# A change to a kernel

A Trainium2 kernel in raw Bass. Each change is traced through the code before it is run; then its result is given, and at the end why.

## The inputs

From the reference program:

~~~python
kernel_name = 'mk_gnn_ffn_d1_gnn_r32_3e41f7'
~~~

The reference program's inputs, by name, type and shape:

~~~text
x: float32 [50000, 256]
src: int32 [50000]
dst: int32 [50000]
L0_gnn_W1: float32 [256, 256]
L0_gnn_b1: float32 [256]
L0_gnn_W2: float32 [256, 256]
L0_gnn_b2: float32 [256]
L0_ffn_W_fx: float32 [256, 512]
L0_ffn_b_fx: float32 [512]
L0_ffn_W_x: float32 [256, 512]
L0_ffn_b_x: float32 [512]
L0_ffn_W_slice: float32 [64, 64]
L0_ffn_b_slice: float32 [64]
L0_ffn_W_q: float32 [64, 64]
L0_ffn_W_k: float32 [64, 64]
L0_ffn_W_v: float32 [64, 64]
L0_ffn_W_out: float32 [512, 256]
L0_ffn_b_out: float32 [256]
L0_ffn_temperature: float32 [1, 8, 1, 1]
~~~

## The kernel

This version passes the check below. Parts that the changes do not touch are left out, as marked.

~~~python
from contextlib import ExitStack
import concourse.bass as bass
from concourse import mybir
F32 = mybir.dt.float32
F32R = mybir.dt.float32r
BF16 = mybir.dt.bfloat16
I32 = mybir.dt.int32
ACT = mybir.ActivationFunctionType
ALU = mybir.AluOpType
AX = mybir.AxisListType
P = 128
D = 256
KD = D // P
SLOTS = 4
GROUP = P * SLOTS
HEADS = 8
HD = 64
SL = 64
HS = HEADS * SL
CH = HS // P
# ... lines 21 to 26 stand in the diff
    step = GROUP * 2
    return (n + step - 1) // step * step
def wait(engine, semaphore, value):
    if isinstance(value, int) and value <= 0:
        return
    engine.wait_ge(semaphore, value)
def carry(engine, passed):
    engine.sem_inc(passed, 1)
def loop(engine, m, group):
    for b in range(RING):
        group(0, b)
    if m.iters > 3:
        with engine.Fori(1, m.iters - 2) as it:
            for b in range(RING):
                group(it, b)
    for it in range(max(1, m.iters - 2), m.iters):
        for b in range(RING if it < m.iters - 1 else m.last):
# ... lines 44 to 46 left out
def ring_wait(engine, semaphores, it, b, increment, uses_back=0):
    wait(engine, semaphores[b], increment * (it + 1 - uses_back))
def shifted_group(m, it, b, by):
    if isinstance(it, int) and RING * it + b + by >= m.ng:
        return None
    return it + (b + by) // RING, (b + by) % RING
def edge_group(dram, g):
    view = dram[0:dram.shape[0] // GROUP * GROUP, :].rearrange("(g j p) d -> g p j d", p=P, j=SLOTS)
    return view[bass.ds(g, 1), :, :, :].rearrange("g p j d -> p (g j) d")
def grouped(dram, width):
    return dram[0:dram.shape[0] // GROUP * GROUP, :].rearrange(
        "(g p j) d -> g p (j d)", p=P, j=SLOTS)
def one_group(view, g, width):
    return view[bass.ds(g, 1), :, :].rearrange("g p (j d) -> p (g j) d", d=width)
# ... lines 61 to 70 left out
def count_degrees(nc, m):
# ... lines 72 to 75 left out
    with ExitStack() as ctx:
        sb = lambda n, s, d=F32: ctx.enter_context(nc.sbuf_tensor(n, s, d))
        sem = lambda n: ctx.enter_context(nc.semaphore(n))
# ... lines 79 to 92 left out
        before, ones = sb("before", [P, P]), sb("ones", [P, P])
# ... lines 94 to 96 left out
        dst_in, prev_in, rows_in, zeroed = sem("dst_in"), sem("prev_in"), sem("rows_in"), sem("zeroed")
# ... lines 98 to 104 left out
        def _(sp):
            sp.dma_start(m.dst_i[:, :], m.dst_cols).then_inc(dst_in, 16)
            sp.dma_start(prev_i[:, :], m.prev_cols).then_inc(prev_in, 16)
            sp.dma_start(m.src_i[:, :], m.src_cols).then_inc(rows_in, 16)
            sp.dma_start(m.b1[:, :], m.b1_dram.partition_broadcast(P)).then_inc(rows_in, 16)
            sp.dma_start(m.b2[:, :], m.b2_dram.partition_broadcast(P)).then_inc(rows_in, 16)
            sp.dma_start(m.b_out[:, :], m.b_out_dram.partition_broadcast(P)).then_inc(rows_in, 16)
            sp.wait_ge(zeroed, 1)
            for table in m.table:
                sp.dma_start(table[m.np:m.np + GROUP, :].rearrange("(p j) d -> p (j d)", j=SLOTS),
                             zeros[:, :]).then_inc(rows_in, 16)
            sp.wait_ge(rows_in, 96)
        @block.gpsimd
        def _(pool):
# ... lines 119 to 143 left out
            def group(it, b):
# ... lines 145 to 151 left out
                pool.tensor_copy(lo_now[:, b % 2, :], lo_f[:, bass.ds(g * SLOTS, SLOTS)]).then_inc(lo_copied, 1)
# ... lines 153 to 160 left out
        def _(dve):
# ... lines 162 to 174 left out
            dve.tensor_scalar(hi_f[:, :], hi_i[:, :], float(-(nt // 2)), None, ALU.add).then_inc(digits, 1)
            dve.wait_ge(digits, 2)
            dve.wait_ge(consts, 2)
            def group(it, b):
                g = RING * it + b
                for j in range(SLOTS):
                    t = g * SLOTS + j
                    wait(dve, counted, t - ring_tiles + 1)
                    dve.tensor_scalar(hot_hi[:, b * SLOTS + j, :], iota_hi[:, :], hi_f[:, bass.ds(t, 1)], None,
# ... lines 184 to 189 left out
            def link(done):
                links[0] += 1
                done.then_inc(linked, 1)
# ... lines 193 to 198 left out
            dve.tensor_scalar(degree[:, :], counts[:, :], 1.0, 1e-12, ALU.add, ALU.max).then_inc(degree_ok, 1)
# ... lines 200 to 250 left out
def transform(nc, m, conv):
# ... lines 252 to 254 left out
    with ExitStack() as ctx:
        sb = lambda n, s, d=F32: ctx.enter_context(nc.sbuf_tensor(f"{n}{conv}", s, d))
        new_semaphore = cleared_semaphores(nc, ctx)
        sem = lambda n: new_semaphore(f"{n}{conv}")
# ... lines 259 to 266 left out
        mean_var = sb("mean_var", [P, 2, SLOTS, 2])
# ... lines 268 to 274 left out
        if conv == 0:
            base = sb("base_now", [P, RING, SLOTS, D])
            scale, shift = sb("scale", [P, RING, SLOTS]), sb("shift", [P, RING, SLOTS])
            scale_ok, scaled, base_ok = sem("scale_ok"), sem("scaled"), sem("base_ok")
            base_stored = [sem(f"base_stored{b}_") for b in range(RING)]
        else:
            row_now = sb("row_now", [P, RING, SLOTS], I32)
            squares = sb("squares", [P, D])
            found_in = [sem(f"found_in{b}_") for b in range(RING)]
            row_ok, made_safe, squared = sem("row_ok"), sem("made_safe"), sem("squared")
        w_in, w_split = sem("w_in"), sem("w_split")
        rows_in = [sem(f"rows_in{b}_") for b in range(RING)]
        stored = [sem(f"stored{b}_") for b in range(RING)]
        stats_ok, mean_ok, var_ok, cent_ok = sem("stats_ok"), sem("mean_ok"), sem("var_ok"), sem("cent_ok")
# ... lines 289 to 296 left out
        def _(sp):
            sp.dma_start(w[:, :, :], weights.rearrange("(k p) n -> p k n", p=P)).then_inc(w_in, 16)
            ahead = RING + conv
            def load(g, b):
# ... lines 301 to 304 left out
                sp.dma_start(rows[:, b, :, :], one_group(source, g, D)).then_inc(rows_in[b], 16)
# ... lines 306 to 323 left out
        def _(dve):
# ... lines 325 to 329 left out
            def rest_of(it, b, h):
# ... lines 331 to 333 left out
                dve.tensor_tensor(lo[:, k, :, :, :], turned[:, k, :, :, :], hi[:, k, :, :, :].bitcast(F32),
                                  ALU.subtract).then_inc(lo_ok, 1)
            def row_factor(it, b):
                g, c = RING * it + b, b % 2
                wait(dve, out_ok, 2 * (g - 3))
                dve.tensor_tensor(factor[:, b, :], inverse[:, c, :], m.dinv[:, bass.ds(g * SLOTS, SLOTS)],
                                  ALU.mult).then_inc(factor_ok, 1)
# ... lines 341 to 411 left out
        def _(pool):
# ... lines 413 to 421 left out
            def group(it, b):
# ... lines 423 to 426 left out
                for j in range(SLOTS):
                    pool.indirect_dma_start(
                        out=rows[:, b, j, :], out_offset=None, in_=m.table[0],
                        in_offset=bass.IndirectOffsetOnAxis(ap=row_now[:, b, j:j + 1], axis=0), compute_op=ALU.add
# ... lines 431 to 433 left out
        def _(act):
# ... lines 435 to 437 left out
            def sum_squares(it, b, h):
                g, c = RING * it + b, b % 2
                for j in (2 * h, 2 * h + 1):
                    act.wait_ge(cent_ok, SLOTS * g + j + 1)
                    wait(act, squared, SLOTS * g + j)
                    act.activation(squares[:, :], cent[:, c, j, :], ACT.Square,
                                   accum_out=var[:, c, j:j + 1]).then_inc(squared, 1)
# ... lines 445 to 447 left out
            def make_base(it, b):
                act.wait_ge(scale_ok, 2 * (RING * it + b + 1))
                ring_wait(act, base_stored, it, b, 16, uses_back=1)
                for j in range(SLOTS):
                    act.activation(base[:, b, j, :], rows[:, b, j, :], ACT.Identity,
                                   bias=shift[:, b, j:j + 1], scale=scale[:, b, j:j + 1]).then_inc(scaled, 1)
# ... lines 454 to 458 left out
            def scale_product(it, b, h):
# ... lines 460 to 464 left out
                for j in (2 * h, 2 * h + 1):
                    done = act.activation(out[:, b, j, :], product[:, place(b, h), j % 2, :], ACT.Copy,
                                          scale=factor[:, b, j:j + 1])
# ... lines 468 to 498 left out
        def _(pe):
            pe.wait_ge(w_split, 2)
            def turn(it, b, h):
# ... lines 502 to 504 left out
                for i in range(2):
                    for c in range(KD):
                        done = pe.transpose(turned[:, place(b, h), i, c, :],
                                            cent[:, b % 2, 2 * h + i, c * P:(c + 1) * P], m.ident[:, :])
                done.then_inc(turned_ok, 1)
            def multiply(it, b, h):
# ... lines 511 to 513 left out
                for i in range(2):
# ... lines 515 to 519 left out
                    for c in range(KD):
                        done = pe.matmul(product[:, k, i, :], lo[:, k, i, c, :], w_hi[:, c, :],
# ... lines 522 to 538 left out
def sum_sorted_edges(nc, m, conv):
    messages, table = m.messages[conv], m.table[conv]
    with ExitStack() as ctx:
        sb = lambda n, s, d=F32: ctx.enter_context(nc.sbuf_tensor(f"s_{n}{conv}", s, d))
        new_semaphore = cleared_semaphores(nc, ctx)
        sem = lambda n: new_semaphore(f"s_{n}{conv}")
# ... lines 545 to 550 left out
        total = [ctx.enter_context(nc.psum_tensor(f"s_total{i}_{conv}", [P, D], F32)) for i in range(SLOTS)]
# ... lines 552 to 554 left out
        src_ok, same_ok, total_ok, merged_ok = (sem(n) for n in ("src_ok", "same_ok", "total_ok", "merged_ok"))
        block = ctx.enter_context(nc.Block())
        @block.sync
        def _(sp):
# ... lines 559 to 562 left out
            def group(it, b):
# ... lines 564 to 568 left out
                sp.dma_start(edge_group(table, g), merged[:, b, :, :]).then_inc(stored[b], 16)
# ... lines 570 to 575 left out
        def _(dve):
            def sources(it, b):
                ring_wait(dve, gathered, it, b, 64, uses_back=1)
                dve.tensor_copy(src_now[:, b, :], m.src_i[:, bass.ds((RING * it + b) * SLOTS, SLOTS)]
                                ).then_inc(src_ok, 1)
            def group(it, b):
# ... lines 582 to 585 left out
                ring_wait(dve, row_in, it, b, 16)
                wait(dve, total_ok, SLOTS * (g - 1))
# ... lines 588 to 596 left out
        def _(pool):
            def group(it, b):
                g = RING * it + b
                pool.wait_ge(src_ok, g + 1)
                wait(pool, total_ok, SLOTS * (g - RING + 1))
                carry(pool, m.pool_passed)
                for j in range(SLOTS):
                    pool.indirect_dma_start(
                        out=got[:, b, j, :], out_offset=None, in_=messages,
                        in_offset=bass.IndirectOffsetOnAxis(ap=src_now[:, b, j:j + 1], axis=0)
# ... lines 607 to 609 left out
        def _(pe):
            def own(it, b, j):
                g = RING * it + b
                t = g * SLOTS + j
                if j == 0:
                    ring_wait(pe, gathered, it, b, 64)
# ... lines 616 to 618 left out
                done = pe.matmul(total[j][:, :], same[:, b % 2, j, :], got[:, b, j, :], start=True, stop=first)
                if first:
                    done.then_inc(total_ok, 1)
            def carried(it, b, j):
# ... lines 623 to 627 left out
                pe.matmul(total[j][:, :], same_as_last[:, b % 2, j, :], before, start=False, stop=True
                          ).then_inc(total_ok, 1)
# ... lines 630 to 641 left out
        def _(act):
            def group(it, b):
                ring_wait(act, stored, it, b, 16, uses_back=1)
                for j in range(SLOTS):
                    t = (RING * it + b) * SLOTS + j
                    act.wait_ge(total_ok, t + 1)
                    act.activation(merged[:, b, j, :], total[j][:, :], ACT.Copy).then_inc(merged_ok, 1)
            loop(act, m, group)
def sum_any_edges(nc, m, conv):
    first_block = [0, 1, 3, 6]
    messages, table = m.messages[conv], m.table[conv]
    table_rows = grouped(table, D)
    with ExitStack() as ctx:
        sb = lambda n, s, d=F32: ctx.enter_context(nc.sbuf_tensor(f"{n}{conv}", s, d))
        new_semaphore = cleared_semaphores(nc, ctx)
        sem = lambda n: new_semaphore(f"{n}{conv}")
# ... lines 658 to 669 left out
        total = ctx.enter_context(nc.psum_tensor(f"total{conv}", [P, 2, SLOTS, D], F32))
# ... lines 671 to 675 left out
        total_ok, merged_ok, zeroed, cleared = sem("total_ok"), sem("merged_ok"), sem("any_zeroed"), sem("cleared")
# ... lines 677 to 698 left out
        def _(dve):
            def pair(i, b):
# ... lines 701 to 705 left out
                wait(dve, total_ok, 2 * (g - 1))
# ... lines 707 to 712 left out
                for q in range(SLOTS):
                    dve.scalar_tensor_tensor(
# ... lines 715 to 717 left out
                        accum_out=n_before[:, b, q:q + 1]).then_inc(before_ok, 1)
# ... lines 719 to 724 left out
                dve.tensor_tensor(moved[:, b, :], not_owner[:, b, :], to_spare[:, b, :], ALU.mult
# ... lines 726 to 728 left out
                dve.tensor_tensor(target[:, b, :], moved[:, b, :], m.dst_f[:, cols], ALU.add
# ... lines 730 to 732 left out
        def _(pool):
            pool.memset(zeros[:, :, :], 0.0).then_inc(zeroed, 1)
            def gather(g, b):
                pool.wait_ge(src_ok, g + 1)
                wait(pool, total_ok, 2 * (g - 1))
                carry(pool, m.pool_passed)
                for q in range(SLOTS):
                    pool.indirect_dma_start(
                        out=got[:, b, q, :], out_offset=None, in_=messages,
                        in_offset=bass.IndirectOffsetOnAxis(ap=src_now[:, b, q:q + 1], axis=0)
                    ).then_inc(gathered[b], 16)
            def scatter(i, b):
# ... lines 745 to 749 left out
                for q in range(SLOTS):
                    pool.indirect_dma_start(
                        out=table, out_offset=bass.IndirectOffsetOnAxis(ap=target[:, b, q:q + 1], axis=0),
                        in_=merged[:, b, q, :], in_offset=None, compute_op=ALU.add
# ... lines 754 to 765 left out
        def _(pe):
            def pair(i, b):
# ... lines 768 to 770 left out
                for h in range(2):
                    wait(pe, merged_ok, 2 * (g - 2) + h + 1)
                    for owner in (2 * h, 2 * h + 1):
                        for q in range(owner, SLOTS):
                            done = pe.matmul(total[:, b, owner, :],
                                             same[:, b, first_block[q] + owner, :], got[:, b, q, :],
                                             start=q == owner, stop=q == SLOTS - 1)
                    done.then_inc(total_ok, 1)
            pairs(pe, pair)
        @block.scalar
        def _(act):
            def pair(i, b):
                g = i * 2 + b
                wait(act, added[b], 64 * i)
                for h in range(2):
                    act.wait_ge(total_ok, 2 * g + h + 1)
                    act.activation(merged[:, b, 2 * h:2 * h + 2, :], total[:, b, 2 * h:2 * h + 2, :],
                                   ACT.Copy).then_inc(merged_ok, 1)
            pairs(act, pair)
def prepare_attention(nc, m):
    with ExitStack() as ctx:
        sb = lambda n, s, d=F32: ctx.enter_context(nc.sbuf_tensor(n, s, d))
        sem = lambda n: ctx.enter_context(nc.semaphore(n))
        wx_t = sb("wx_t", [HD, HEADS, D])
        w_slice = sb("w_slice", [HD, SL])
        bx_t = sb("bx_t", [HD, HEADS])
        b_slice = sb("b_slice", [1, SL])
        temp, clipped, inv_temp = sb("temp", [P, HEADS]), sb("clipped", [P, HEADS]), sb("inv_temp", [P, HEADS])
        bias0, bias = sb("bias0", [1, HS]), sb("bias", [1, HS])
        rest1, rest2 = sb("rest1", [1, HS]), sb("rest2", [1, HS])
        parts = sb("parts", [1, 3, HS], BF16)
        folded = ctx.enter_context(nc.psum_tensor("folded", [P, KD, HS], F32))
        bias_ps = ctx.enter_context(nc.psum_tensor("bias_ps", [1, HS], F32))
# ... lines 804 to 817 left out
        def _(pool):
            pool.memset(m.ones3[:, :], 1.0).then_inc(m.const_ok, 1)
            pool.memset(m.y[:, :, :, D:D + 2], 1.0).then_inc(m.const_ok, 1)
            pool.memset(m.half[:, :], -0.5).then_inc(m.const_ok, 1)
            pool.wait_ge(m.const_ok, 3)
        @block.tensor
        def _(pe):
            pe.wait_ge(inputs_in, 80)
            for c in range(KD):
                for h in range(HEADS):
                    pe.matmul(folded[:, c, h * SL:(h + 1) * SL], wx_t[:, h, c * P:(c + 1) * P],
                              w_slice[:, :], start=True, stop=True)
            for h in range(HEADS):
                done = pe.matmul(bias_ps[:, h * SL:(h + 1) * SL], bx_t[:, h:h + 1], w_slice[:, :],
                                 start=True, stop=True)
            done.then_inc(projected, 1)
        @block.vector
        def _(dve):
# ... lines 836 to 841 left out
            for c in range(KD):
                dve.tensor_tensor(m.w_logit[:, c, :].rearrange("p (h s) -> p h s", h=HEADS),
                                  folded[:, c, :].rearrange("p (h s) -> p h s", h=HEADS),
                                  inv_temp[:, :, None].to_broadcast([P, HEADS, SL]), ALU.mult
                                  ).then_inc(projected, 1)
            heads = lambda a: a[:, :].rearrange("p (h s) -> p h s", h=HEADS)
            dve.tensor_tensor(heads(bias0), heads(bias_ps),
                              b_slice[:, None, :].to_broadcast([1, HEADS, SL]), ALU.add).then_inc(step, 1)
            dve.wait_ge(step, 3)
            dve.tensor_tensor(heads(bias), heads(bias0),
                              inv_temp[0:1, :, None].to_broadcast([1, HEADS, SL]), ALU.mult).then_inc(step, 1)
            dve.wait_ge(step, 4)
            dve.tensor_copy(parts[:, 0, :], bias[:, :]).then_inc(step, 1)
            dve.wait_ge(step, 5)
            dve.tensor_tensor(rest1[:, :], bias[:, :], parts[:, 0, :], ALU.subtract).then_inc(step, 1)
            dve.wait_ge(step, 6)
            dve.tensor_copy(parts[:, 1, :], rest1[:, :]).then_inc(step, 1)
            dve.wait_ge(step, 7)
            dve.tensor_tensor(rest2[:, :], rest1[:, :], parts[:, 1, :], ALU.subtract).then_inc(step, 1)
            dve.wait_ge(step, 8)
            dve.tensor_copy(parts[:, 2, :], rest2[:, :]).then_inc(step, 1)
            dve.wait_ge(projected, 3)
            dve.tensor_copy(m.w_hi[:, :, :], m.w_logit[:, :, :]).then_inc(projected, 1)
            dve.wait_ge(projected, 4)
            dve.tensor_tensor(m.w_lo[:, :, :], m.w_logit[:, :, :], m.w_hi[:, :, :].bitcast(F32), ALU.subtract
                              ).then_inc(projected, 1)
            dve.wait_ge(projected, 5)
def attend_tokens(nc, m):
    last_rows = (m.n - (m.ng - 1) * GROUP) // SLOTS
    message_rows, base_rows = grouped(m.messages[1], D), grouped(m.base, D)
    x1_dram, weights_dram = grouped(m.x1, D), grouped(m.slice_weights, HS)
    with ExitStack() as ctx:
        sb = lambda n, s, d=F32: ctx.enter_context(nc.sbuf_tensor(n, s, d))
        sem = lambda n: ctx.enter_context(nc.semaphore(n))
# ... lines 876 to 891 stand in the diff
        rows_in = [sem(f"a_rows_in{b}") for b in range(RING)]
# ... lines 893 to 906 stand in the diff
                    step(it, b, j)
            loop(engine, m, group)
        def tile_before(it, b, j, by):
            k = b * SLOTS + j - by
            return (it, k // SLOTS, k % SLOTS) if k >= 0 else (it - 1, RING - 1, SLOTS + k)
        number = lambda it, b, j: (RING * it + b) * SLOTS + j
# ... lines 913 to 919 stand in the diff
            def group(it, b):
                g = RING * it + b
                sp.wait_ge(x1_ok, SLOTS * (g + 1))
                sp.dma_start(one_group(x1_dram, g, D), x1[:, b % 2, :, :]).then_inc(x1_stored[b % 2], 16)
                later = shifted_group(m, it, b, RING - 1)
                if later is not None:
                    load(g + RING - 1, later[1])
                sp.wait_ge(weights_ok, SLOTS * (g + 1))
                sp.dma_start(one_group(weights_dram, g, HS), weights[:, b, :, :]).then_inc(w_stored[b], 16)
            for g in range(RING - 1):
                load(g, g)
            loop(sp, m, group)
            for b in range(2):
                sp.wait_ge(x1_stored[b], 8 * m.ng)
            for b in range(RING):
                sp.wait_ge(w_stored[b], 16 * slot_uses(m, b))
        @block.scalar
        def _(act):
            def copy_turned(t, par):
# ... lines 939 to 952 stand in the diff
        @block.gpsimd
        def _(pool):
            def find(it, b, j):
# ... lines 956 to 974 stand in the diff
                pool.tensor_tensor(rstd[:, b % 2, two], var[:, b % 2, two], m.half[:, :], ALU.pow
                                   ).then_inc(rstd_ok, 1)
            def normalise(it, b, j):
                t = number(it, b, j)
                pool.wait_ge(inv_ok, t + 1)
                wait(pool, tokens_ok, t - SLOTS * RING + 1)
                if j == 0:
                    ring_wait(pool, w_stored, it, b, 16, uses_back=1)
                pool.tensor_tensor(heads(weights[:, b, j, :]), heads(expd[:, j % 2, :]),
                                   per_head(inv_total[:, j % 2, :]), ALU.mult).then_inc(weights_ok, 1)
            def step(it, b, j):
                t = number(it, b, j)
                nxt, far = shifted_group(m, it, b, 1), shifted_group(m, it, b, 2)
                if 1 <= j < 3 and nxt is not None:
# ... lines 989 to 1003 stand in the diff
            normalise(m.iters - 1, m.last - 1, SLOTS - 1)
        @block.vector
        def _(dve):
            def rows_of(it, b):
                ring_wait(dve, found_in, it, b, 64, uses_back=1)
                dve.tensor_copy(row_now[:, b, :], m.node_row[:, bass.ds((RING * it + b) * SLOTS, SLOTS)]
                                ).then_inc(row_ok, 1)
            def residual_half(it, b, half):
# ... lines 1012 to 1020 stand in the diff
                for j in tiles:
                    dve.wait_ge(x1_ok, g * SLOTS + j + 1)
                    dve.bn_stats(stats[:, c, j, :], x1[:, c, j, :]).then_inc(stats_ok, 1)
                for j in tiles:
                    dve.wait_ge(stats_ok, g * SLOTS + j + 1)
                    carry(dve, m.dve_passed)
                    dve.bn_aggr(mean_var[:, c, j, :], stats[:, c, j, :]).then_inc(mean_ok, 1)
                dve.wait_ge(mean_ok, g * SLOTS + 2 * half + 2)
# ... lines 1029 to 1042 stand in the diff
                dve.tensor_tensor(y_lo[:, par, :, :], turned[par][:, :, :], y_hi[:, par, :, :].bitcast(F32),
# ... lines 1044 to 1050 stand in the diff
            def step(it, b, j):
                t = number(it, b, j)
                nxt, far = shifted_group(m, it, b, 1), shifted_group(m, it, b, 3)
# ... lines 1054 to 1060 stand in the diff
                if 1 <= j < 3 and nxt is not None:
                    residual_half(*nxt, j - 1)
# ... lines 1063 to 1079 stand in the diff
        @block.tensor
        def _(pe):
            def turn(it, b, j):
                t = number(it, b, j)
                pe.wait_ge(y_ok, t + 1)
                wait(pe, lo_ok, t - 1)
                for c in range(KD):
# ... lines 1087 to 1093 stand in the diff
                    pe.matmul(logits[par][:, :], y_hi[:, par, c, :], m.w_hi[:, c, :], start=False, stop=False)
                    pe.matmul(logits[par][:, :], y_hi[:, par, c, :], m.w_lo[:, c, :], start=False, stop=False)
                pe.wait_ge(lo_ok, t + 1)
                for c in range(KD):
                    done = pe.matmul(logits[par][:, :], y_lo[:, par, c, :], m.w_hi[:, c, :],
                                     start=False, stop=c == KD - 1)
                done.then_inc(logits_ok, 1)
            def add_tokens(it, b, j):
                t = number(it, b, j)
                pe.wait_ge(weights_ok, t + 1)
                at = t if isinstance(t, int) else None
                rows = last_rows if at is not None and at >= m.nt - SLOTS else P
                for c in range(CH):
                    done = pe.matmul(m.tokens[c][:, :], weights[0:rows, b, j, c * P:(c + 1) * P],
                                     m.y[0:rows, b % 2, j, 0:D + 1], start=at == 0, stop=at == m.nt - 1)
                done.then_inc(tokens_ok, 1)
            def step(it, b, j):
# ... lines 1111 to 1113 left out
                if at is None or at < m.nt - 2:
                    turn(*((it, b, j + 2) if j + 2 < SLOTS else (*shifted_group(m, it, b, 1), j + 2 - SLOTS)))
                if at is None or at >= 2:
# ... lines 1117 to 1122 left out
def mix_tokens(nc, m):
    with ExitStack() as ctx:
        sb = lambda n, s, d=F32: ctx.enter_context(nc.sbuf_tensor(n, s, d))
        sem = lambda n: ctx.enter_context(nc.semaphore(n))
        ps = lambda n, s: ctx.enter_context(nc.psum_tensor(n, s, F32))
        w_fx, b_fx = sb("w_fx", [P, KD, HEADS * HD]), sb("b_fx", [1, HEADS * HD])
        w_q, w_k, w_v = sb("w_q", [HD, HD]), sb("w_k", [HD, HD]), sb("w_v", [HD, HD])
        w_out = sb("w_out", [HD, HEADS, D])
        safe, inv = sb("m_safe", [P, CH]), sb("m_inv", [P, CH])
        mean_y = sb("mean_y", [P, CH, D + 1])
        mean_t, share = sb("mean_t", [P, KD, HS]), sb("share", [1, HS])
        token_t = sb("token_t", [HD, HS])
        q_t, k_t, v = sb("q_t", [HD, HS]), sb("k_t", [HD, HS]), sb("v", [SL, HS])
        top, total, inv_total = sb("m_top", [SL, HEADS]), sb("m_total", [SL, HEADS]), sb("m_inv_total", [SL, HEADS])
        shifted, expd, probs, probs_t = (sb(n, [SL, HS]) for n in ("m_shifted", "m_expd", "probs", "probs_t"))
        out_t = sb("out_t", [HD, HEADS, P])
        bank = [ps(f"mix{i}", [P, HS]) for i in range(4)]
        inputs_in, zero_ok, step, made = sem("m_inputs_in"), sem("m_zero_ok"), sem("m_step"), sem("m_made")
        exp_ok = sem("m_exp_ok")
        block = ctx.enter_context(nc.Block())
        heads = lambda a: a.rearrange("p (h s) -> p h s", h=HEADS)
        per_head = lambda a: a[:, :, None].to_broadcast([SL, HEADS, SL])
        head = lambda h: slice(h * SL, (h + 1) * SL)
# ... lines 1146 to 1156 left out
        def _(pe):
            pe.wait_ge(inputs_in, 96)
            pe.wait_ge(step, 6)
            for c in range(CH):
                for k in range(KD):
                    pe.transpose(bank[k][:, c * P:(c + 1) * P], mean_y[:, c, k * P:(k + 1) * P], m.ident[:, :])
                done = pe.transpose(bank[2][0:1, c * P:(c + 1) * P], mean_y[:, c, D:D + 1], m.ident[:, :])
            done.then_inc(made, 1)
            pe.wait_ge(step, 9)
            for h in range(HEADS):
# ... lines 1167 to 1169 left out
                done = pe.matmul(bank[3][0:HD, head(h)], b_fx[:, head(h)], share[:, head(h)],
                                 start=False, stop=True)
            done.then_inc(made, 1)
# ... lines 1173 to 1175 left out
            for h in range(HEADS):
                done = pe.matmul(bank[2][0:SL, head(h)], token_t[:, head(h)], w_v[:, :], start=True, stop=True)
            done.then_inc(made, 1)
            pe.wait_ge(step, 13)
            for h in range(HEADS):
                done = pe.matmul(bank[3][0:SL, head(h)], q_t[:, head(h)], k_t[:, head(h)], start=True, stop=True)
            done.then_inc(made, 1)
            pe.wait_ge(step, 18)
            for h in range(HEADS):
                done = pe.transpose(bank[0][0:SL, head(h)], probs[:, head(h)], m.ident[0:SL, 0:SL])
            done.then_inc(made, 1)
            pe.wait_ge(step, 19)
            for h in range(HEADS):
                done = pe.matmul(bank[1][0:HD, head(h)], v[:, head(h)], probs_t[:, head(h)], start=True, stop=True)
            done.then_inc(made, 1)
            pe.wait_ge(step, 21)
            for c in range(CH):
                half = slice(c % 2 * D, (c % 2 + 1) * D)
                pe.matmul(bank[2 + c // 2][:, half], out_t[:, 2 * c, :], w_out[:, 2 * c, :], start=True, stop=False)
                done = pe.matmul(bank[2 + c // 2][:, half], out_t[:, 2 * c + 1, :], w_out[:, 2 * c + 1, :],
                                 start=False, stop=True)
            done.then_inc(made, 1)
        @block.scalar
        def _(act):
            act.wait_ge(step, 15)
            act.activation(expd[:, :], shifted[:, :], ACT.Exp, scale=float(HD) ** -0.5).then_inc(exp_ok, 1)
        @block.vector
        def _(dve):
            for c in range(CH):
                last = dve.tensor_scalar(safe[:, c:c + 1], m.tokens[c][:, D:D + 1], TOKEN_EPS, None, ALU.add)
# ... lines 1206 to 1209 left out
            for c in range(CH):
                dve.tensor_scalar(mean_y[:, c, :], m.tokens[c][:, :], inv[:, c:c + 1], None, ALU.mult
# ... lines 1212 to 1222 left out
            dve.tensor_reduce(top[:, :], heads(bank[3][0:SL, :]), AX.X, ALU.max).then_inc(step, 1)
            dve.wait_ge(step, 14)
            dve.tensor_tensor(heads(shifted[:, :]), heads(bank[3][0:SL, :]), per_head(top[:, :]),
                              ALU.subtract).then_inc(step, 1)
            dve.wait_ge(exp_ok, 1)
            dve.tensor_reduce(total[:, :], heads(expd[:, :]), AX.X, ALU.add).then_inc(step, 1)
            dve.wait_ge(step, 16)
            dve.reciprocal(inv_total[:, :], total[:, :]).then_inc(step, 1)
            dve.wait_ge(step, 17)
            dve.tensor_tensor(heads(probs[:, :]), heads(expd[:, :]), per_head(inv_total[:, :]),
                              ALU.mult).then_inc(step, 1)
            dve.wait_ge(made, 5)
            dve.tensor_copy(probs_t[:, :], bank[0][0:SL, :]).then_inc(step, 1)
            dve.wait_ge(made, 6)
            dve.wait_ge(zero_ok, 1)
            outs = bank[1][0:HD, :].rearrange("p (c a s) -> p c a s", a=2, s=SL)
            slots = out_t[:, :, :].rearrange("p (c a) s -> p c a s", a=2)
            for a in range(2):
                dve.tensor_copy(slots[:, :, a, a * SL:(a + 1) * SL], outs[:, :, a, :]).then_inc(step, 1)
# ... lines 1242 to 1246 left out
def write_output(nc, m):
    weights_dram, x1_dram, out_dram = grouped(m.slice_weights, HS), grouped(m.x1, D), grouped(m.out, D)
    with ExitStack() as ctx:
        sb = lambda n, s, d=F32: ctx.enter_context(nc.sbuf_tensor(n, s, d))
        sem = lambda n: ctx.enter_context(nc.semaphore(n))
        weights = sb("o_weights", [P, RING, SLOTS, HS])
        x1, out = (sb(n, [P, RING, SLOTS, D]) for n in ("o_x1", "o_out"))
# ... lines 1254 to 1256 left out
        turned = [ctx.enter_context(nc.psum_tensor(f"o_turned{i}", [P, CH, P], F32)) for i in range(2)]
        product = [ctx.enter_context(nc.psum_tensor(f"o_product{i}", [P, D], F32)) for i in range(2)]
        rows_in = [sem(f"o_rows_in{b}") for b in range(RING)]
# ... lines 1260 to 1269 left out
        def _(sp):
            def load(g, b):
                wait(sp, turned_ok, SLOTS * (g - RING + 1))
                wait(sp, base_ok, SLOTS * (g - RING + 1))
                sp.dma_start(weights[:, b, :, :], one_group(weights_dram, g, HS)).then_inc(rows_in[b], 16)
                sp.dma_start(x1[:, b, :, :], one_group(x1_dram, g, D)).then_inc(rows_in[b], 16)
# ... lines 1276 to 1288 left out
        def _(pe):
            pe.wait_ge(split, 2)
            def multiply(t, par):
# ... lines 1292 to 1297 left out
                for c in range(CH):
                    done = pe.matmul(product[par][:, :], lo[:, par, c, :], mixed_hi[:, c, :],
                                     start=False, stop=c == CH - 1)
                done.then_inc(product_ok, 1)
            def step(it, b, j, t):
                if j == 0:
                    ring_wait(pe, rows_in, it, b, 32)
                wait(pe, lo_ok, t - 1)
                for c in range(CH):
                    done = pe.transpose(turned[j % 2][:, c, :], weights[:, b, j, c * P:(c + 1) * P], m.ident[:, :])
                done.then_inc(turned_ok, 1)
# ... lines 1309 to 1320 left out
        def _(pool):
            def step(it, b, j, t):
                if j == 0:
                    ring_wait(pool, rows_in, it, b, 32)
                    wait(pool, out_ok, t - SLOTS)
                pool.tensor_tensor(base[:, b % 2, j, :], x1[:, b, j, :], m.b_out[:, :], ALU.add).then_inc(base_ok, 1)
            steps(pool, step)
        @block.vector
        def _(dve):
# ... lines 1330 to 1333 left out
            def finish(it, b, j, t):
                if j == 0:
                    ring_wait(dve, stored, it, b, 16, uses_back=1)
# ... lines 1337 to 1340 left out
            def step(it, b, j, t):
                dve.wait_ge(hi_ok, t + 1)
                wait(dve, product_ok, t - 1)
                dve.tensor_tensor(lo[:, j % 2, :, :], turned[j % 2][:, :, :], hi[:, j % 2, :, :].bitcast(F32),
                                  ALU.subtract).then_inc(lo_ok, 1)
# ... lines 1346 to 1354 left out
def gnn_and_slice_attention(nc, ins, out, n):
# ... lines 1356 to 1371 left out
    m.table = [dram(f"table{c}", m.np + GROUP, D) for c in range(2)]
    m.base = dram("base", m.np, D)
    m.x1 = dram("x1", m.np, D)
    m.slice_weights = dram("slice_weights", m.np, HS)
    with ExitStack() as ctx:
        sb = lambda name, s, d=F32: ctx.enter_context(nc.sbuf_tensor(name, s, d))
        m.ident = sb("ident", [P, P])
        m.earlier = sb("earlier", [P, GROUP])
# ... lines 1380 to 1388 left out
        m.half = sb("half", [P, 2])
        m.mixed = sb("mixed", [P, CH, D])
        m.const_ok, m.pool_passed, m.dve_passed = (
            ctx.enter_context(nc.semaphore(name)) for name in ("const_ok", "pool_passed", "dve_passed"))
# ... lines 1393 to 1398 left out
        m.tokens = [ctx.enter_context(nc.psum_tensor(f"tokens{c}", [P, D + 1], F32)) for c in range(CH)]
# ... lines 1400 to 1439 left out
~~~

## The check

Each version is built for the chip and then run in the instruction-level simulator with its race detector on. The run must end, and the outputs must be finite and agree with the reference within bounds. A version can fail by a data race, a semaphore race, a deadlock, NaN or inf, wrong values, a read of memory that it has not written, or a refusal by the build. The simulator fills memory that was never written with NaN and refuses most reads of bytes that still belong to an earlier tile. The race detector takes semaphore waits and drains, with what follows from them, as order. Queue order serves between TensorE's matmuls and transposes, except in the row-tile case below; on another engine it does not order a compute instruction's write after an earlier compute instruction's read, whatever the distance. It also counts as data races, when nothing orders them, two engines on one PSUM bank and 32-partition quadrant, reads included; two matmuls from different row tiles of one tiling mode into one bank and quadrant; and two Pool instructions in which different Q7 cores both read or both write the same 16 partitions, the cores being counted from each operand's start partition. A wait on an engine's compute instruction covers its earlier compute instructions. Most reads of SBUF or PSUM bytes last written under another tensor's name are refused, padding included.

## Change 1, to the kernel above

~~~diff
--- before.py
+++ after.py
@@ -21,6 +21,7 @@
 LN_EPS = 1e-5
 TOKEN_EPS = 1e-5
 RING = 4
+WIDE = 4
 class Model:
     pass
 def padded(n):
@@ -876,16 +877,16 @@
         ps = lambda n, s: ctx.enter_context(nc.psum_tensor(n, s, F32))
         message = sb("message", [P, RING, SLOTS, D])
         base = sb("a_base", [P, RING, SLOTS, D])
-        found = sb("a_found", [P, RING, SLOTS, D])
         row_now = sb("a_row_now", [P, RING, SLOTS], I32)
         x1 = sb("x1_now", [P, 2, SLOTS, D])
         stats = sb("a_stats", [P, 2, SLOTS, 6])
         mean_var = sb("a_mean_var", [P, 2, SLOTS, 2])
         var, rstd = sb("a_var", [P, 2, SLOTS]), sb("a_rstd", [P, 2, SLOTS])
         y_hi, y_lo = sb("y_hi", [P, 2, KD, P], F32R), sb("y_lo", [P, 2, KD, P], F32R)
-        shifted = sb("shifted", [P, 2, HS])
+        mean_shift = sb("a_mean_shift", [P, 2, SLOTS])
+        shifted = sb("shifted", [P, 2, WIDE * SL])
         expd = sb("expd", [P, 2, HS])
-        top, total, inv_total = sb("top", [P, 2, HEADS]), sb("total", [P, 2, HEADS]), sb("inv_total", [P, 2, HEADS])
+        neg_top, total, inv_total = sb("neg_top", [P, 2, HEADS]), sb("total", [P, 2, HEADS]), sb("inv_total", [P, 2, HEADS])
         weights = sb("weights", [P, RING, SLOTS, HS])
         turned = [ps(f"y_turned{i}", [P, KD, P]) for i in range(2)]
         logits = [ps(f"logits{i}", [P, HS]) for i in range(2)]
@@ -893,14 +894,15 @@
         found_in = [sem(f"a_found_in{b}") for b in range(RING)]
         x1_stored = [sem(f"x1_stored{b}") for b in range(2)]
         w_stored = [sem(f"w_stored{b}") for b in range(RING)]
-        row_ok, both_ok, x1_ok, stats_ok, mean_ok, var_ok, rstd_ok, y_ok = (
-            sem("a_" + n) for n in ("row_ok", "both_ok", "x1_ok", "stats_ok", "mean_ok", "var_ok", "rstd_ok", "y_ok"))
+        row_ok, x1_ok, stats_ok, mean_ok, var_ok, rstd_ok, mean_shift_ok, y_ok = (
+            sem("a_" + n) for n in ("row_ok", "x1_ok", "stats_ok", "mean_ok", "var_ok", "rstd_ok", "mean_shift_ok",
+                                    "y_ok"))
         turned_ok, hi_ok, lo_ok, logits_ok, top_ok, shifted_ok, exp_ok, total_ok, inv_ok, weights_ok, tokens_ok = (
             sem("a_" + n) for n in ("turned_ok", "hi_ok", "lo_ok", "logits_ok", "top_ok", "shifted_ok", "exp_ok",
                                     "total_ok", "inv_ok", "weights_ok", "tokens_ok"))
         block = ctx.enter_context(nc.Block())
-        heads = lambda a: a.rearrange("p (h s) -> p h s", h=HEADS)
-        per_head = lambda a: a[:, :, None].to_broadcast([P, HEADS, SL])
+        heads = lambda a: a.rearrange("p (h s) -> p h s", s=SL)
+        per_head = lambda a: a[:, :, None].to_broadcast([P, a.shape[1], SL])
         def steps(engine, step):
             def group(it, b):
                 for j in range(SLOTS):
@@ -913,7 +915,6 @@
         @block.sync
         def _(sp):
             def load(g, b):
-                wait(sp, both_ok, SLOTS * (g - RING + 1))
                 wait(sp, x1_ok, SLOTS * (g - RING + 1))
                 sp.dma_start(message[:, b, :, :], one_group(message_rows, g, D)).then_inc(rows_in[b], 16)
                 sp.dma_start(base[:, b, :, :], one_group(base_rows, g, D)).then_inc(rows_in[b], 16)
@@ -939,14 +940,32 @@
                 act.wait_ge(turned_ok, t + 1)
                 wait(act, logits_ok, t - 1)
                 act.activation(y_hi[:, par, :, :], turned[par][:, :, :], ACT.Copy).then_inc(hi_ok, 1)
+            def y_half(it, b, half):
+                g, c = RING * it + b, b % 2
+                act.wait_ge(mean_shift_ok, 2 * g + half + 1)
+                if half == 0:
+                    wait(act, tokens_ok, SLOTS * (g - 1))
+                for j in (2 * half, 2 * half + 1):
+                    act.activation(m.y[:, c, j, 0:D], x1[:, c, j, :], ACT.Identity,
+                                   bias=mean_shift[:, c, j:j + 1], scale=rstd[:, c, j:j + 1]).then_inc(y_ok, 1)
             def step(it, b, j):
                 t = number(it, b, j)
+                nxt = shifted_group(m, it, b, 1)
+                if j >= 2 and nxt is not None:
+                    y_half(*nxt, j - 2)
                 if not (isinstance(t, int) and t >= m.nt - 2):
                     copy_turned(t + 2, j % 2)
                 act.wait_ge(shifted_ok, t + 1)
-                wait(act, total_ok, t - 1)
+                wait(act, inv_ok, t - 1)
                 wait(act, weights_ok, t - 1)
-                act.activation(expd[:, j % 2, :], shifted[:, j % 2, :], ACT.Exp).then_inc(exp_ok, 1)
+                act.activation(expd[:, j % 2, 0:WIDE * SL], shifted[:, j % 2, :], ACT.Exp)
+                for h in range(WIDE, HEADS):
+                    done = act.activation(expd[:, j % 2, h * SL:(h + 1) * SL], logits[j % 2][:, h * SL:(h + 1) * SL],
+                                          ACT.Exp, bias=neg_top[:, j % 2, h:h + 1],
+                                          accum_out=total[:, j % 2, h:h + 1])
+                done.then_inc(exp_ok, 1)
+            for half in range(2):
+                y_half(0, 0, half)
             copy_turned(0, 0)
             copy_turned(1, 1)
             steps(act, step)
@@ -956,19 +975,12 @@
                 g = RING * it + b
                 if j == 0:
                     pool.wait_ge(row_ok, g + 1)
-                    wait(pool, both_ok, SLOTS * (g - RING + 1))
+                    ring_wait(pool, rows_in, it, b, 32)
                     carry(pool, m.pool_passed)
                 pool.indirect_dma_start(
-                    out=found[:, b, j, :], out_offset=None, in_=m.table[1],
-                    in_offset=bass.IndirectOffsetOnAxis(ap=row_now[:, b, j:j + 1], axis=0)
+                    out=message[:, b, j, :], out_offset=None, in_=m.table[1],
+                    in_offset=bass.IndirectOffsetOnAxis(ap=row_now[:, b, j:j + 1], axis=0), compute_op=ALU.add
                 ).then_inc(found_in[b], 16)
-            def add_half(it, b, half):
-                if half == 0:
-                    ring_wait(pool, rows_in, it, b, 32)
-                    ring_wait(pool, found_in, it, b, 64)
-                for j in (2 * half, 2 * half + 1):
-                    pool.tensor_tensor(message[:, b, j, :], message[:, b, j, :], found[:, b, j, :], ALU.add
-                                       ).then_inc(both_ok, 1)
             def rstd_half(it, b, half):
                 pool.wait_ge(var_ok, (RING * it + b) * 2 + half + 1)
                 two = slice(2 * half, 2 * half + 2)
@@ -989,15 +1001,11 @@
                     rstd_half(*nxt, j - 1)
                 if far is not None:
                     find(*far, j)
-                if j < 2 and nxt is not None:
-                    add_half(*nxt, j)
                 if not (isinstance(t, int) and t == 0):
                     normalise(*tile_before(it, b, j, 1))
             for b in range(2):
                 for j in range(SLOTS):
                     find(0, b, j)
-            for half in range(2):
-                add_half(0, 0, half)
             for half in range(2):
                 rstd_half(0, 0, half)
             steps(pool, step)
@@ -1012,9 +1020,10 @@
                 g, c = RING * it + b, b % 2
                 if half == 0:
                     wait(dve, x1_stored[c], 16 * (RING // 2 * it + b // 2))
+                    wait(dve, y_ok, SLOTS * (g - 1))
+                    ring_wait(dve, found_in, it, b, 64)
                 tiles = (2 * half, 2 * half + 1)
                 for j in tiles:
-                    dve.wait_ge(both_ok, g * SLOTS + j + 1)
                     dve.scalar_tensor_tensor(x1[:, c, j, :], message[:, b, j, :],
                                              m.dinv[:, bass.ds(g * SLOTS + j, 1)], base[:, b, j, :],
                                              ALU.mult, ALU.add).then_inc(x1_ok, 1)
@@ -1029,14 +1038,12 @@
                 two = slice(2 * half, 2 * half + 2)
                 dve.tensor_scalar(var[:, c, two], mean_var[:, c, two, 1], LN_EPS, None, ALU.add
                                   ).then_inc(var_ok, 1)
-            def y_half(it, b, half):
+            def mean_shift_half(it, b, half):
                 g, c = RING * it + b, b % 2
                 dve.wait_ge(rstd_ok, 2 * g + half + 1)
-                if half == 0:
-                    wait(dve, tokens_ok, SLOTS * (g - 1))
-                for j in (2 * half, 2 * half + 1):
-                    dve.tensor_scalar(m.y[:, c, j, 0:D], x1[:, c, j, :], mean_var[:, c, j, 0:1],
-                                      rstd[:, c, j:j + 1], ALU.subtract, ALU.mult).then_inc(y_ok, 1)
+                two = slice(2 * half, 2 * half + 2)
+                dve.scalar_tensor_tensor(mean_shift[:, c, two], mean_var[:, c, two, 0], -1.0, rstd[:, c, two],
+                                         ALU.mult, ALU.mult).then_inc(mean_shift_ok, 1)
             def rest_of(t, par):
                 dve.wait_ge(hi_ok, t + 1)
                 wait(dve, logits_ok, t - 1)
@@ -1044,7 +1051,8 @@
                                   ALU.subtract).then_inc(lo_ok, 1)
             def sums(t, par):
                 dve.wait_ge(exp_ok, t + 1)
-                dve.tensor_reduce(total[:, par, :], heads(expd[:, par, :]), AX.X, ALU.add).then_inc(total_ok, 1)
+                dve.tensor_reduce(total[:, par, 0:WIDE], heads(expd[:, par, 0:WIDE * SL]), AX.X, ALU.add
+                                  ).then_inc(total_ok, 1)
                 dve.wait_ge(total_ok, t + 1)
                 wait(dve, weights_ok, t - 1)
                 dve.reciprocal(inv_total[:, par, :], total[:, par, :]).then_inc(inv_ok, 1)
@@ -1054,7 +1062,7 @@
                 if j == 0 and far is not None:
                     rows_of(*far)
                 if j >= 2 and nxt is not None:
-                    y_half(*nxt, j - 2)
+                    mean_shift_half(*nxt, j - 2)
                 par = j % 2
                 if not (isinstance(t, int) and t == m.nt - 1):
                     rest_of(t + 1, 1 - par)
@@ -1063,17 +1071,18 @@
                 if not (isinstance(t, int) and t == 0):
                     sums(t - 1, 1 - par)
                 dve.wait_ge(logits_ok, t + 1)
-                dve.tensor_reduce(top[:, par, :], heads(logits[par][:, :]), AX.X, ALU.max).then_inc(top_ok, 1)
+                wait(dve, exp_ok, t - 1)
+                dve.tensor_reduce(neg_top[:, par, :], heads(logits[par][:, :]), AX.X, ALU.max, negate=True
+                                  ).then_inc(top_ok, 1)
                 dve.wait_ge(top_ok, t + 1)
-                wait(dve, exp_ok, t - 1)
-                dve.tensor_tensor(heads(shifted[:, par, :]), heads(logits[par][:, :]),
-                                  per_head(top[:, par, :]), ALU.subtract).then_inc(shifted_ok, 1)
+                dve.tensor_tensor(heads(shifted[:, par, :]), heads(logits[par][:, 0:WIDE * SL]),
+                                  per_head(neg_top[:, par, 0:WIDE]), ALU.add).then_inc(shifted_ok, 1)
             for b in range(3):
                 rows_of(0, b)
             for half in range(2):
                 residual_half(0, 0, half)
             for half in range(2):
-                y_half(0, 0, half)
+                mean_shift_half(0, 0, half)
             rest_of(0, 0)
             steps(dve, step)
             sums(m.nt - 1, 1)
@@ -1087,7 +1096,7 @@
                     done = pe.transpose(turned[j % 2][:, c, :], m.y[:, b % 2, j, c * P:(c + 1) * P], m.ident[:, :])
                 done.then_inc(turned_ok, 1)
             def project(t, par):
-                wait(pe, shifted_ok, t - 1)
+                wait(pe, exp_ok, t - 1)
                 pe.matmul(logits[par][:, :], m.ones3[:, :], m.bias_rows[:, :], start=True, stop=False)
                 pe.wait_ge(hi_ok, t + 1)
                 for c in range(KD):
~~~

### Trace

1. Hunks in order.
- `WIDE = 4` added; `WIDE * SL` = 256.
- `found` removed; `mean_shift` [P,2,4] added; `shifted` shrinks to 256 columns; `top` becomes `neg_top`.
- `both_ok` removed, `mean_shift_ok` added; `heads` and `per_head` take any head count.
- SP `load` loses its `both_ok` wait.
- ScalarE gains `y_half` (writes `m.y`, increments `y_ok`). It waits on `inv_ok` instead of `total_ok`. It runs one Exp on `shifted` and four on PSUM `logits`, with bias `neg_top` and `accum_out=total`.
- Pool `find` accumulates into `message` after a `rows_in` wait; `add_half` and its calls are removed.
- `residual_half` waits on `y_ok` and `found_in`, not `both_ok`.
- VectorE `y_half` becomes `mean_shift_half`; its `tokens_ok` wait goes.
- `sums` reduces heads 0 to 3 only.
- The max gets `negate=True`; the `exp_ok` wait moves above it; `shifted` is formed by add. The prologue calls `mean_shift_half`.
- TensorE `project` waits on `exp_ok` instead of `shifted_ok`.

2. `message`. Is the accumulating gather ordered with the load, the reader and the next load?
- `find(g)` at j = 0 runs `ring_wait(pool, rows_in, it, b, 32)`, which is 32·(it+1). Each use of slot b adds 16 + 16, so for g = 5 (it = 1, b = 1) the value 64 covers the second use.
- The Trainium skill, "DMA: Bandwidth & Descriptors", says an accumulating DMA must wait for the earlier DMA's semaphore and must come from GpSimd. Both hold, and the four gathers hit disjoint j slices.
- The reader waits `ring_wait(dve, found_in, it, b, 64)`, four gathers of 16.
- `load(g)` waits `x1_ok >= 4(g-3)`, which is all four reads of group g−4. Those reads followed `found_in` of g−4, so the removed `both_ok` waits are replaced.
- Can `rows_in[b]` or `found_in[b]` overshoot? The next load needs `x1_ok` of g, which follows `find(g)`. The next gathers need `row_ok` from `rows_of(g+4)`, which waits `found_in` with `uses_back=1`, and they also need that load. Each count is exact.

3. Deadlock through the new Pool wait on `rows_in`?
- Prologue: `find(0,0,·)` and `find(0,1,·)` need loads 0 and 1, which are issued with non-positive waits.
- In Pool group g, `find(g+2)` needs `load(g+2)`, which SP issues in group g−1. Before it, SP waits `x1_ok >= 4g`, then `weights_ok >= 4(g-1)` from group g−2, and `x1_ok >= 4(g-1)`.
- The last weight of group g−2 is normalised at Pool step (g−1, 0). `x1` of group g−1 is made during VectorE group g−2. Both come earlier, so no cycle forms.

4. `x1`, `rstd`, `mean_shift`, `m.y`: ScalarE is now a reader and writer.
- Read after write: `y_half(g)` waits `mean_shift_ok >= 2g+half+1`, giving 1 and 2 in the prologue, 3 and 4 for g = 1. That VectorE op followed `rstd_ok`, which followed `var_ok`, `mean_ok`, `stats_ok` and `x1_ok`.
- `x1[:, c]` is overwritten by group g after ScalarE reads of g−2. `wait(dve, y_ok, 4(g-1))` is 4 for g = 2, which is tiles 0 to 3. Half 1 follows in the same queue behind that wait.
- The `mean_shift` and `mean_var` writes of g follow the same wait. `y_ok >= 4(g-1)` also implies `mean_shift_half(g-2)` finished. `rstd_half(g)` follows `var_ok` of g, so it also follows the `y_ok` wait.
- `m.y[:, c]` of g against `add_tokens` of g−2: `wait(act, tokens_ok, 4(g-1))`. A wait on TensorE covers its earlier `turn` reads.
- `y_ok` now has one incrementing engine, in tile order.

5. Do the `y_ok` waits close a cycle?
- VectorE waits in step (g−1, 1) for `y_half(g-2)`, issued at ScalarE steps (g−3, 2) and (g−3, 3), long before.
- At step (g, 2), t = 4g+2, ScalarE runs `y_half(g+1, 0)` before `copy_turned(t+2)`. TensorE `turn(t+2)` needs `y_ok >= t+3`, which that call supplies.
- The call needs `mean_shift_half` at the head of VectorE step t. That needs `rstd_half` at Pool step (g, 1), which needs `var_ok` from VectorE step (g, 1).
- It also needs `tokens_ok >= 4g`, tile t−3. The condition `at >= 2` suggests `add_tokens` lags two tiles, placing it in TensorE step t−1.
- Lines 1111–1113 and 1117–1122 are left out, so the placement of `project` and `add_tokens` is not shown.

6. PSUM `logits[par]` is [P,512] fp32, one bank. The Trainium skill, "PSUM — Partial Sum Buffer", warns that ScalarE and VectorE reads of one bank and quadrant collide.
- VectorE reads of tile t end with the op that increments `shifted_ok`. ScalarE reads after `act.wait_ge(shifted_ok, t + 1)`.
- `project(t+2)` waits `exp_ok >= t+1`. That increment sits on the last of the five activations of tile t and covers the earlier four.
- VectorE reads tile t+2 after `logits_ok >= t+3`. All three pairings are ordered.
- Cycle through `exp_ok`? `project(t)` needs exp(t−2), which sits behind `copy_turned(t)` in ScalarE step t−2. `turn(t)` is issued in TensorE step t−2.
- `turn(t)` waits `lo_ok >= t-1` (`rest_of(t-2)`, VectorE step t−3), and `copy_turned(t)` waits `logits_ok >= t-1`. `project(t)` needs `hi_ok >= t+1` anyway, so `turn(t)` already precedes it. Step indices never rise along this chain, and a whole round of it leads from `project(t)` back to `project(t-2)`.

7. `total`, `expd`, `neg_top`, `shifted`.
- ScalarE writes `total[:, par, 4:8]` for t after `inv_ok >= t-1`, the reciprocal of t−2, its last reader. That wait also covers `total_ok` for the `expd` overwrite. `weights_ok >= t-1` covers the Pool read.
- `sums(t-2)` is issued in VectorE step t−1, ahead of `shifted(t)`, so the wait is met.
- VectorE writes `total[:, par, 0:4]`. It follows `exp_ok >= t+1`, which follows that `inv_ok` wait. The reciprocal reads all eight columns, all written.
- The `neg_top` overwrite follows `wait(dve, exp_ok, t - 1)`, which also covers `shifted`. The bias read follows `top_ok`, then `shifted_ok`.
- `accum_out` on ScalarE is used on a reused `var` slot in `sum_squares`. The four outputs here are distinct columns, each fed by one 64-column head.

8. Operands and values.
- ScalarE may read PSUM and take [P,1] bias and scale pointers. The add has a single PSUM input.
- Shapes match: [P,4,64] against `per_head` of four columns, and [P,2] in `mean_shift_half`.
- x·rstd + (−mean·rstd) equals (x−mean)·rstd up to fp32 rounding. exp(l + (−max)) is unchanged, and its argument is at most 0.
- `negate=True` on `tensor_reduce`: the Trainium skill does not say.
- The dtype of `m.y` is declared in lines left out. If it is float32r, ScalarE writing that dtype is already shown by `y_hi`.
- SBUF use shrinks by about 18 KiB per partition; PSUM use is unchanged.

9. Weighing. No printed line leaves an unordered access, a miscounted semaphore or a cycle. The riskiest new access is the ScalarE read of the `logits` bank, closed by `act.wait_ge(shifted_ok, t + 1)` and `wait(pe, exp_ok, t - 1)`. Next is the accumulate into `message`, closed by the `rows_in` and `found_in` ring waits. The remaining doubt lies in `negate=True` and the unseen TensorE step. The version is expected to pass.

Verdict before the run: it passes the check (chance of passing: 77 in 100).

### Result

The version passed the check.

## Why change 1 passed

A near version failed with a data race:

~~~text
PsumBankConflict: PSUM bank conflict (core 0): Activation READ(logits0) and the earlier DVE READ(logits0) both use PSUM bank 6, partitions 0-31, and nothing orders them: the earlier instruction is DVE instruction #5325 and engine Activation is only synchronized with DVE instructions through #5324.
Prior Instruction I-10902 : DVE TensorTensor wait:S[a_top_ok]>=1 out=[dt.float32@shifted_set:[[512, 128], [1, 256]]] in=[dt.float32@logits0_set:[[512, 128], [1, 256]], dt.float32@neg_top_set:[[16, 128], [1, 4], [0, 64]]] op=AluOpType.add  update:S[a_shifted_ok]++1
[cut]
~~~

From that version to this one:

~~~diff
--- before.py
+++ after.py
@@ -956,13 +956,13 @@
                 if not (isinstance(t, int) and t >= m.nt - 2):
                     copy_turned(t + 2, j % 2)
-                act.wait_ge(top_ok, t + 1)
+                act.wait_ge(shifted_ok, t + 1)
                 wait(act, inv_ok, t - 1)
                 wait(act, weights_ok, t - 1)
+                act.activation(expd[:, j % 2, 0:WIDE * SL], shifted[:, j % 2, :], ACT.Exp)
                 for h in range(WIDE, HEADS):
-                    act.activation(expd[:, j % 2, h * SL:(h + 1) * SL], logits[j % 2][:, h * SL:(h + 1) * SL],
-                                   ACT.Exp, bias=neg_top[:, j % 2, h:h + 1],
-                                   accum_out=total[:, j % 2, h:h + 1])
-                act.wait_ge(shifted_ok, t + 1)
-                act.activation(expd[:, j % 2, 0:WIDE * SL], shifted[:, j % 2, :], ACT.Exp).then_inc(exp_ok, 1)
+                    done = act.activation(expd[:, j % 2, h * SL:(h + 1) * SL], logits[j % 2][:, h * SL:(h + 1) * SL],
+                                          ACT.Exp, bias=neg_top[:, j % 2, h:h + 1],
+                                          accum_out=total[:, j % 2, h:h + 1])
+                done.then_inc(exp_ok, 1)
             for half in range(2):
                 y_half(0, 0, half)
~~~

The change makes ScalarE a second reader of `logits[par]`, a [P, 512] fp32 tensor that fills one PSUM bank. VectorE reads that bank twice per tile: the max that increments `top_ok`, then the add that increments `shifted_ok`. The Trainium skill, "PSUM — Partial Sum Buffer", states the deciding rule: two engines on one bank and quadrant collide, reads against reads included, even at disjoint columns. The message agrees.

The line that holds the order is `act.wait_ge(shifted_ok, t + 1)`, placed ahead of all five activations. The near version had `act.wait_ge(top_ok, t + 1)` there and waited on `shifted_ok` only after the four reads of `logits`. That covered the max, likely DVE #5324, but not the add, #5325 (I-10902, `update:S[a_shifted_ok]++1`). The add reads columns 0 to 255 of `logits0` while ScalarE reads columns 256 to 511, in bank 6.

Before the change VectorE's second read was a subtract over all 512 columns, and ScalarE's Exp read `shifted`, never `logits`. On the other side, `wait(pe, exp_ok, t - 1)` holds the next write of the bank, and `done.then_inc(exp_ok, 1)` sits on the last PSUM read. The simulator pass settles nothing about a chip run (not run).

The trace in hindsight. Step 6 decided it: it cited the bank rule and closed the ScalarE read with `act.wait_ge(shifted_ok, t + 1)`, the line the near version placed too late.

Step 8's "SBUF use shrinks by about 18 KiB per partition" is borne out by a recount. `found` frees 4·4·256·4 = 16384 bytes, `shifted` frees 2·256·4 = 2048, and `mean_shift` adds 32. That is 18400 bytes, so 18 KiB holds. 

Step 5 guessed the lag of `add_tokens` from left-out lines, and step 8 rested on the unseen dtype of `m.y`. The pass settles, for build and simulator, `negate=True`, that dtype, the reuse of `accum_out` columns and the absence of a cycle in the TensorE step.

To carry over. To carry over, when a change gives a PSUM bank a reader on a second engine, check that this reader is ordered, by its own wait or by what follows from another engine's wait, after the other engine's last access to that bank before it, not only after an earlier one; disjoint columns and read-only access do not separate them.
